# A change to a kernel

A Trainium2 kernel in raw Bass. Each change is traced through the code before it is run; then its result is given, and at the end why.

## The inputs

From the reference program:

~~~python
kernel_name = 'mk_gnn_resnorm_d1_gnn_r8_5285e3'
~~~

The reference program's inputs, by name, type and shape:

~~~text
x: float32 [6250, 128]
src: int32 [200000]
dst: int32 [200000]
L0_gnn_W1: float32 [128, 128]
L0_gnn_b1: float32 [128]
L0_gnn_g1: float32 [128]
L0_gnn_bt1: float32 [128]
L0_gnn_We1: float32 [256, 128]
L0_gnn_be1: float32 [128]
L0_gnn_We2: float32 [128, 1]
L0_gnn_be2: float32 [1]
L0_gnn_Wn1: float32 [128, 128]
L0_gnn_bn1: float32 [128]
L0_gnn_Wn2: float32 [128, 1]
L0_gnn_bn2: float32 [1]
L0_gnn_Wg: float32 [256, 128]
L0_gnn_bg: float32 [128]
L0_gnn_g2: float32 [128]
L0_gnn_bt2: float32 [128]
~~~

## The kernel

This version passes the check below. Parts that the changes do not touch are left out, as marked.

~~~python
import concourse.bass as bass
from concourse import mybir
from contextlib import ExitStack
def gnn_layer(nc, x, src, dst, W1, b1, g1, bt1, We1, be1, We2, be2, Wg, bg, g2, bt2, out):
    f32, bf16, i32, u32 = mybir.dt.float32, mybir.dt.bfloat16, mybir.dt.int32, mybir.dt.uint32
    ALU, ACT, AX = mybir.AluOpType, mybir.ActivationFunctionType, mybir.AxisListType.X
    ds = bass.ds
    P = 128
    EPS = 1e-5
    N, D = x.shape
    E = src.shape[0]
    BLOCKS = -(-N // P)
# ... lines 13 to 18 left out
    TILES = 4
# ... lines 20 to 22 left out
    GE = TILES * P
    GROUPS = -(-E // (GE * SLOTS)) * SLOTS
    RW = 2048
    RT, RG = RW // P, RW // GE
    ROWS = GROUPS * GE // RW
# ... lines 28 to 30 left out
    assert ROWS * RW == GROUPS * GE and 96 < ROWS <= P and FULL == ROWS - 1 and REST and 0 < FULL - EVEN < 16
    STAGED = HALF * TILES
    EDGE_TILES = GROUPS * TILES
    WINDOWS = 4
    NEAR = P // 2
    NEARS = BLOCKS * P // NEAR
# ... lines 37 to 54 left out
    GROUPS_OF = tuple(slice(TILE_OF[c] // TILES, (TILE_OF[c] + TILES_OF[c]) // TILES) for c in range(CHUNKS))
    CHUNK_TILES = sum(TILES_OF)
    CHUNK_GROUPS = CHUNK_TILES // TILES
    UNITS = BLOCKS + 1
    UNIT_TILES = sum(CAPS)
    HALVES = UNIT_TILES // 2
    SLOT_TILES = tuple(UNITS * cap for cap in CAPS)
# ... lines 62 to 67 left out
    DOUBLE_GROUPS = HALVES * (BLOCKS - 1) - UNIT_GROUPS
# ... lines 69 to 80 left out
    assert HALVES == 4 and max(PART_TILES) <= P and UNITS % max(PARTS_OF) == 0 and sum(PARTS_OF) == 4
    assert 0 <= DOUBLE_GROUPS < BLOCKS - 1 and FIRST_PAIR_GROUP >= FIRST_UNIT_GROUP + 4
    ctx = ExitStack()
    with ctx:
        def sb(name, shape, dt=f32):
            return ctx.enter_context(nc.sbuf_tensor(name, shape, dt))
        def sem(name):
            return ctx.enter_context(nc.semaphore(name))
        table = nc.dram_tensor("node_table", [(UNITS + 1) * P, 2 * D], f32)
        slot_rows = nc.dram_tensor("slot_rows", [2, UNITS * UNIT_TILES, P], bf16)
# ... lines 91 to 99 left out
        src_idx = sb("src_idx", [P, EDGE_TILES + SLOTS * TILES], i32)
        dst_in = sb("dst_in", [P, EDGE_TILES])
        region = sb("region", [P, SLOTS * TILES * 2 * D])
# ... lines 103 to 110 left out
        b_window = sb("b_window", [P, WINDOWS, 2, D], bf16)
        node_bc = sb("node_bc", [P, WINDOWS, GE], bf16)
        onehot = node_bc[:, WINDOWS - 1, :].rearrange("p (t n) -> p t n", n=P)
        onehotT = sb("onehotT", [P, 2, TILES, P], bf16)
        weighted = sb("weighted", [P, 2, TILES, NEAR])
        score = sb("score", [P, 2, TILES])
        weight = sb("weight", [P, 2, TILES])
        relu_dot = sb("relu_dot", [P, TILES, D], bf16)
        shifted = sb("shifted", [P, TILES])
# ... lines 120 to 194 left out
        ident_bf = sb("ident_bf", [P, P], bf16)
        iota_sb = sb("iota_sb", [P, SLOT_TILES[0]])
        iota_bf = sb("iota_bf", [P, P], bf16)
        earlier = sb("earlier", [P, P], bf16)
# ... lines 199 to 209 left out
        over = sb("over", [P, BLOCK_COUNTS + 1])
        bad = sb("bad", [P, 1])
        late = sb("late", [1, 1])
        any_bad = sb("any_bad", [1, 1])
        chunk_ok = sb("chunk_ok", [P, 1])
        bad_int = sb("bad_int", [1, 1], i32)
        chunk_first = sb("chunk_first", [P, CHUNKS])
        chunk_first_int = sb("chunk_first_int", [1, CHUNKS], i32)
        chunk_shift = sb("chunk_shift", [P, CHUNK_GROUPS])
        from_row = sb("from_row", [1, GROUPS], i32)
        chunk_window = sb("chunk_window", [P, CHUNKS, 3, D], bf16)
        unit_score = sb("unit_score", [P, 2, 2])
        unit_weight = sb("unit_weight", [P, 2, 2])
        shifts = sb("shifts", [P, NEARS + 2])
        eps = sb("eps", [P, 1])
        w1_sb = sb("w1_sb", [P, D])
        we1_sb = sb("we1_sb", [P, 2 * D])
        wg_sb = sb("wg_sb", [P, 2, D])
        b1_bc, be1_bc, we2_bc, g2_bc, bt2_bc = (sb(n, [P, D]) for n in ("b1_bc", "be1_bc", "we2_bc", "g2_bc", "bt2_bc"))
        g1_col, bt1_col, bg_col = (sb(n, [P, 1]) for n in ("g1_col", "bt1_col", "bg_col"))
        be2_bc = sb("be2_bc", [P, 1])
        least = sb("least", [P, RG])
        greatest = sb("greatest", [P, RG])
        first_int = sb("first_int", [P, RG], i32)
        span_int = sb("span_int", [P, RG], i32)
        first_row = sb("first_row", [1, LAG + GROUPS + B_AHEAD], i32)
        more_row = sb("more_row", [1, GROUPS], i32)
        most_more = sb("most_more", [1, 1], i32)
        last_window = sb("last_window", [1, GROUPS], i32)
        first_bc = sb("first_bc", [P, GROUPS])
        psum = ctx.enter_context(nc.psum_tensor("psum", [P, 4096], f32))
        BANK = 512
        ps_pair = [psum[:, 2 * i * BANK:2 * i * BANK + W] for i in range(4)]
        ps_x, ps_pre, ps_a, ps_h = ps_pair
        ps_b = [ps_pair[3], ps_pair[2]]
# ... lines 245 to 252 stand in the diff
        iota = iota_sb[:, 0:P]
        iota1 = iota_sb[:, 1:1 + P]
        ps_rank = psum[:, BANK:BANK + BATCH * BLOCKS]
        ps_count = psum[:, BANK:BANK + BLOCK_COUNTS + 1]
        SLOT_AT = (7 * BANK, 5 * BANK, 5 * BANK + 2 * SLOT_TILES[1])
        ps_slots = [psum[:, at:at + 2 * n] for at, n in zip(SLOT_AT, SLOT_TILES)]
        ps_slot_banks = [psum[:, 7 * BANK:7 * BANK + 2 * SLOT_TILES[0]], psum[:, 5 * BANK:5 * BANK + 2 * (SLOT_TILES[1] + SLOT_TILES[2])]]
        ps_slotsT = [psum[:, at:at + 2 * parts * P].rearrange("c (i n) -> c i n", n=P) for at, parts in zip((7 * BANK, 5 * BANK, 5 * BANK + 2 * P), PARTS_OF)]
        ps_unit = [psum[:, b * BANK:(b + 1) * BANK].rearrange("p (t f) -> p t f", f=2 * D) for b in (1, 5)]
        ps_chunk = psum[:, 7 * BANK:7 * BANK + CHUNKS * P].rearrange("p (c n) -> p c n", n=P)
        x_in = [sem(f"x_in{i}") for i in range(STEPS)]
        src_loaded = sem("src_loaded")
        dst_loaded = sem("dst_loaded")
        params_in = sem("params_in")
        late_params_in = sem("late_params_in")
        pads_set = sem("pads_set")
        spread_zeroed = sem("spread_zeroed")
        consts_zeroed = sem("consts_zeroed")
        consts_set = sem("consts_set")
        ident_bf_set = sem("ident_bf_set")
        src_cast = sem("src_cast")
        dst_cast = sem("dst_cast")
        cols_T = sem("cols_T")
        cols_out = sem("cols_out")
        extremes_set = sem("extremes_set")
        first_set = sem("first_set")
        span_set = sem("span_set")
        rows_in = sem("rows_in")
        bc_moved = sem("bc_moved")
        bc_in = sem("bc_in")
        more_set = sem("more_set")
        local_set = sem("local_set")
        xT_psum = sem("xT_psum")
        xT_set = sem("xT_set")
        pre_psum = sem("pre_psum")
# ... lines 288 to 328 left out
        weighted_set = sem("weighted_set")
        sum_psum = sem("sum_psum")
        aggr_set = sem("aggr_set")
        more = {n: sem("more_" + n) for n in ("staged", "gathered", "b_loaded", "shifted", "onehot", "onehotT_psum", "onehotT",
# ... lines 333 to 351 left out
        block_rest_set = sem("block_rest_set")
        block_mid_set = sem("block_mid_set")
        block_lo_set = sem("block_lo_set")
        onehot_row_set = sem("onehot_row_set")
# ... lines 356 to 374 left out
        turn_begun = sem("turn_begun")
# ... lines 376 to 396 left out
        def list_columns(n):
            q = n % 4
            return psum[:, BANK * q:BANK * q + 4 * ROWS].rearrange("q (j p) -> q j p", j=4)
# ... lines 400 to 403 left out
        def ring_a(slot):
            return ring[:, slot * TILES:(slot + 1) * TILES, 0:D]
        SPREAD = SORT_ROUNDS
        EDGE_ROUNDS = -(-EDGE_GROUPS // SLOTS)
        def counts(eng, r, base):
            held = {k: eng.snap(r * SLOTS + (k + LEAD + base * SLOTS), min_val=1, max_val=EDGE_GROUPS + LEAD) for k in range(-4, SLOTS)}
            return held.__getitem__
        def counts_of(r):
            return lambda k: r * SLOTS + k + LEAD
        def group_at(r, base, k):
            return r * SLOTS + (k + base * SLOTS + CHUNK_GROUPS)
        def windows_of(r):
            return [(r * 2 + j + 1) * 48 for j in range(2)]
        def windows_at(eng, r, base):
            return [eng.snap(r * 96 + (base * 2 + j + 1) * 48, min_val=48, max_val=96 * EDGE_ROUNDS) for j in range(2)]
        def absolute(g):
            return g + LEAD
        def unit_groups():
            g = FIRST_UNIT_GROUP
            for u in range(1, BLOCKS):
                doubled = u * DOUBLE_GROUPS // (BLOCKS - 1) - (u - 1) * DOUBLE_GROUPS // (BLOCKS - 1)
                for m in range(doubled, HALVES):
                    yield g, HALVES * u + m, doubled and m == 1
                    g += 1
        def pair_stage(g):
            if g < FIRST_PAIR_GROUP:
                return 0, -1
            return divmod(g - FIRST_PAIR_GROUP, PAIR_GROUPS)
        def chunk_of(t):
            return sum(t >= sum(CAPS[:c + 1]) for c in range(CHUNKS))
        def spread_onehot(eng, g_local, out_onehot):
            for half in range(2):
                last = eng.tensor_tensor(out_onehot[:, :, half * NEAR:(half + 1) * NEAR], iota[:, 0:NEAR].unsqueeze(1).to_broadcast([P, TILES, NEAR]),
                                         g_local.unsqueeze(2).to_broadcast([P, TILES, NEAR]), ALU.is_equal)
            return last
        def nodes_onehotT(eng, i, window):
# ... lines 440 to 455 stand in the diff
        def score_edges(eng, i):
            for t in range(TILES):
                last = eng.scalar_tensor_tensor(relu_dot[:, t, :], ps_z[i][:, t, :], 0.0, we2_bc[:, :], ALU.max, ALU.mult,
                                                accum_out=score[:, i, t:t + 1])
            return last
        def sigmoid_score(eng, i):
            return eng.activation(weight[:, i, :], score[:, i, :], ACT.Sigmoid, bias=be2_bc[:, 0:1])
        def weigh(eng, i, of):
            for t in range(TILES):
                last = eng.activation(weighted[:, i, t, :], of[:, t, 0:NEAR], ACT.Copy, scale=weight[:, i, t:t + 1])
            return last
        def sum_rows(eng, i, slot):
            for t in range(TILES):
                last = eng.matmul(ps_sum, ring[:, slot * TILES + t, D:2 * D], weighted[:, i, t, :], start=(t == 0), stop=(t == TILES - 1))
            return last
        def add_sums(eng, first):
            return eng.tensor_tensor(aggrT[:, ds(first, NEAR)], aggrT[:, ds(first, NEAR)], ps_sum, ALU.add)
        def rank_matmuls(eng, i):
            spread = ps_rank.rearrange("p (t j) -> p t j", j=BLOCKS)
            eng.matmul(spread, earlier[:, :], hi_onehot[i], start=True, stop=False)
            for t in range(1, BATCH):
                eng.matmul(spread[:, t:BATCH, :], ones_bf[:, :], hi_onehot[i][:, 0:BATCH - t, :], start=False, stop=False)
            return eng.matmul(spread, ones_bf[:, :], hi_sum[:, i, :].unsqueeze(1).to_broadcast([P, BATCH, BLOCKS]), start=False, stop=True)
        def place_tile(eng, c, i, batch, t, column):
            eng.tensor_scalar(at_slot[:, i, :], iota_bf[:, :], place_f[:, batch, 0, t:t + 1], None, ALU.is_equal)
            return eng.tensor_scalar(at_tile_word[:, i, 0:SLOT_TILES[c]], iota_sb[:, 0:SLOT_TILES[c]], place_f[:, batch, 1, t:t + 1],
                                     lo_dl_word[:, ds(column, 1)], ALU.is_equal, ALU.mult)
        def fill_slots(eng, c, i):
            return eng.matmul(ps_slots[c], at_slot[:, i, :], at_tile[:, i, 0:2 * SLOT_TILES[c]], start=False, stop=True, skip_group_check=True)
        def gather_unit(eng, u2, m):
            for t in range(2):
                tile = 2 * m + t
                c = slice(tile * P, (tile + 1) * P)
                for k in range(PIECES):
                    eng.matmul(ps_unit[m % 2][:, t, :], onehot_row[:, u2, 0, c], block_parts[:, u2, k, :], start=(k == 0), stop=False)
# ... lines 491 to 498 left out
        def h_of_unit(eng, q):
            return eng.activation(h_edge[:, q, :, :], ps_unit[q][:, :, D:2 * D], ACT.Copy)
        def weigh_unit(eng, q):
            for t in range(2):
                last = eng.activation(weighted_unit[:, q, t, :], ps_unit_onehot[:, t, :], ACT.Copy, scale=unit_weight[:, q, t:t + 1])
            return last
        def transpose_unit(eng, u2, m):
            for t in range(2):
                c = slice((2 * m + t) * P, (2 * m + t + 1) * P)
                last = eng.transpose(ps_unit_onehot[:, t, :], onehot_row[:, u2, 1, c], ident_bf[:, :])
# ... lines 509 to 529 left out
        def _(sp):
# ... lines 531 to 560 left out
            sp.sem_inc(slots_free, AHEAD)
# ... lines 562 to 572 left out
            for i in range(2):
                sp.dma_start(b_table[(BLOCKS + i) * P:(BLOCKS + i + 1) * P, :].rearrange("p (k f) -> p k f", k=3), onehot[:, 0:3, :]).then_inc(b_padded, 16)
            sp.dma_start(node_rows[ROWS:ROWS + 1, 0:B_AHEAD * GE].rearrange("o (a n) -> (o a) n", n=P), onehot[0:B_AHEAD * TILES, 0, :]).then_inc(b_padded, 16)
            sp.dma_start(table[BLOCKS * P:(UNITS + 1) * P, :].rearrange("(b p) f -> p b f", p=P),
# ... lines 577 to 582 left out
            def near_b(first, window, loaded):
                of_near = b_table[ds(first, NEAR), :].rearrange("p (k f) -> p k f", k=3)
                sp.dma_start(b_window[0:NEAR, window, :, :], of_near[:, 0:2, :]).then_inc(loaded, 16)
                sp.dma_start(b_window[NEAR:P, window, 0, :], of_near[:, 2, :]).then_inc(loaded, 16)
            def load_window(group, window):
                first = sp.value_load(first_row[0:1, ds(group + LAG, 1)], min_val=0, max_val=BIG)
                near_b(first, window, b_loaded[window])
                sp.dma_start(node_bc[:, window, :], node_flat[0:1, ds(group * GE, GE)].to_broadcast([P, GE])).then_inc(b_loaded[window], 16)
# ... lines 591 to 596 left out
            sp.sem_inc(groups_ready, LEAD - 1)
            for g in range(B_AHEAD):
                load_window(CHUNK_GROUPS + g, g)
            def load_slots(u):
                src_of = slot_rows[:, ds(u * UNIT_TILES, UNIT_TILES), :].rearrange("v c n -> v (c n)").unsqueeze(0)
                sp.dma_start(slot_bc, src_of.to_broadcast([P, 2, ROW])).then_inc(slot_bc_in, 16)
            def load_block(u):
                sp.dma_start(block_rows, table[ds(u * P, P), :]).then_inc(block_in, 16)
            def regular(r, base, k, at):
                sp.wait_ge(gathered[k], (r + (base + 1)) * (16 * TILES))
                sp.sem_inc(groups_ready, 1)
                if k % HALF == HALF - 1:
                    half = k // HALF
                    sp.dma_start(idx_stage[:, half, :],
                                 src_idx[:, ds((r + 1) * (SLOTS * TILES) + (base * SLOTS * TILES + CHUNK_TILES + half * STAGED), STAGED)]).then_inc(idx_staged[half], 16)
                sp.wait_ge(sum_psum, at(k + AHEAD - SLOTS))
                sp.sem_inc(slots_free, 1)
                sp.wait_ge(z_psum, at(k - 1))
                load_window(group_at(r, base, k + B_AHEAD), (k + B_AHEAD) % WINDOWS)
            sp.dma_start(block_rows, table[0:P, :]).then_inc(block_in, 16)
            sp.wait_ge(chunk_first_set, CHUNKS)
            for c in range(CHUNKS):
                chunk_node = sp.value_load(chunk_first_int[0:1, c:c + 1], min_val=0, max_val=BIG)
                sp.dma_start(chunk_window[:, c, :, :], b_table[ds(chunk_node, P), :].rearrange("p (k f) -> p k f", k=3)).then_inc(window_in, 16)
            with sp.Fori(0, SORT_ROUNDS) as r:
                at = counts(sp, r, 0)
                for k in range(SLOTS):
                    regular(r, 0, k, at)
            at = counts_of(SPREAD)
            for k in range(SLOTS):
                if k == 3:
                    sp.wait_ge(slots_set, 2 * CHUNKS)
                    for c in range(CHUNKS):
                        of_chunk = slot_rows[:, :, :].rearrange("v (i u t) n -> v i u t n", i=PARTS_OF[c], t=UNIT_TILES)[:, :, :, sum(CAPS[:c]):sum(CAPS[:c + 1]), :]
                        for v in range(2):
                            for i in range(PARTS_OF[c]):
                                sp.dma_start(of_chunk[v, i], slots_T[0:PART_TILES[c], PART_AT[c] + PARTS_OF[c] * v + i, :]).then_inc(rows_stored, 16)
                if k == 5:
# ... lines 635 to 657 stand in the diff
            for half in range(2):
                sp.wait_ge(idx_staged[half], 16 * (1 + len(range((half + 1) * HALF - 1, EDGE_GROUPS, SLOTS))))
            for j in range(WINDOWS):
                sp.wait_ge(b_loaded[j], 48 * len(range(j, EDGE_GROUPS + B_AHEAD, WINDOWS)))
            sp.wait_ge(more_set, 1)
            any_more = sp.value_load(most_more[0:1, 0:1], min_val=0, max_val=NEARS)
            with sp.If(any_more > 0):
                sp.wait_ge(edges_done, 1)
                done = sp.alloc_register("sp_done")
                sp.reg_mov(done, 1)
                sp.sem_inc(more["aggr"], 1)
                with sp.Fori(0, GROUPS) as g:
                    n = sp.snap(done, min_val=1, max_val=GROUPS * NEARS)
                    sp.wait_ge(more["aggr"], n)
                    sp.dma_start(idx_stage[:, 0, 0:TILES], src_idx[:, ds(g * TILES, TILES)]).then_inc(more["staged"], 16)
                    first = sp.value_load(first_row[0:1, ds(g + LAG, 1)], min_val=0, max_val=BIG)
                    last = sp.value_load(last_window[0:1, ds(g, 1)], min_val=2, max_val=NEARS)
                    start = sp.value_load(from_row[0:1, ds(g, 1)], min_val=0, max_val=1)
                    with sp.Fori(start, last) as w:
                        n = sp.snap(done, min_val=1, max_val=GROUPS * NEARS)
                        sp.wait_ge(more["aggr"], n)
                        at_node = sp.snap((first + w * NEAR).with_bounds(min_val=0, max_val=BIG + P))
                        near_b(at_node, 0, more["b_loaded"])
                        sp.reg_add(done, done, 1)
                sp.wait_ge(edges_done, 2)
                with sp.Fori(0, PAIRS) as p:
                    store_pair(p, p + (PAIRS + 1))
                sp.wait_ge(pair_stored, 16 * (2 * PAIRS + 1))
            sp.wait_ge(pair_stored, 16 * (PAIRS + 1))
            sp.wait_ge(out_set, 1)
            sp.dma_start(out_blocks[:, PAIR_BLOCK + 2 * PAIRS - 2:PAIR_BLOCK + 2 * PAIRS, :], pair_y).then_inc(stored, 16)
            b, n = REST_BLOCKS[1]
            sp.wait_ge(rest_step, REST_STEPS)
            sp.dma_start(out_blocks[:, b:BLOCKS - 1, :], h_all[:, b:BLOCKS - 1, :]).then_inc(stored, 16)
            sp.dma_start(out[(BLOCKS - 1) * P:N, :], h_all[0:LAST, BLOCKS - 1, :]).then_inc(stored, 16)
            sp.wait_ge(out_set, 2)
            sp.dma_start(rest_blocks(out_blocks, 0), rest_blocks(h_all, 0)).then_inc(stored, 16)
            sp.wait_ge(stored, 16 * 4)
        @block.gpsimd
        def _(pool):
            pool.memset(src_idx[:, EDGE_TILES:], 0).then_inc(consts_set, 1)
            pool.memset(ident[:, :], 0.0).then_inc(consts_zeroed, 1)
            pool.memset(eps[:, :], EPS).then_inc(consts_set, 1)
            pool.iota(iota_sb[:, :], pattern=[[1, SLOT_TILES[0]]], base=0, channel_multiplier=0,
                      allow_small_or_imprecise_dtypes=True).then_inc(consts_set, 1)
            pool.iota(shifts[:, :], pattern=[[NEAR, NEARS + 2]], base=0, channel_multiplier=0,
                      allow_small_or_imprecise_dtypes=True).then_inc(consts_set, 1)
            pool.wait_ge(consts_zeroed, 1)
            pool.affine_select(out=ident[:, :], in_=ident[:, :], compare_op=ALU.not_equal, fill=1.0,
                               base=0, pattern=[[-1, P]], channel_multiplier=1).then_inc(consts_set, 1)
            pool.memset(tri, 0.0).then_inc(consts_zeroed, 1)
            pool.iota(lane1[:, :], pattern=[[0, 1]], base=1, channel_multiplier=1,
                      allow_small_or_imprecise_dtypes=True).then_inc(chunk_step, 1)
            pool.iota(lane0[:, :], pattern=[[0, 1]], base=0, channel_multiplier=1,
                      allow_small_or_imprecise_dtypes=True).then_inc(chunk_step, 1)
            pool.wait_ge(consts_zeroed, 2)
# ... lines 714 to 719 stand in the diff
            pool.wait_ge(late_params_in, 16 * LATE_PARAMS)
            with pool.Fori(0, STEPS) as i:
                pool.wait_ge(xT_psum, i + 1)
                pool.tensor_tensor(steps(x_all, i), steps(x_all, i), step_bc(bt2_bc), ALU.add).then_inc(xb_set, 1)
            pool.wait_ge(table_stored, 32 * STEPS)
            pool.wait_ge(cols_T, 8)
            pool.wait_ge(local_rows_stored, 16)
            def gather_group(r, k):
                half, c = k // HALF, (k % HALF) * TILES
                if k % HALF == 0:
                    pool.wait_ge(idx_staged[half], (r + 1) * 16)
                pool.wait_ge(slots_free, r * SLOTS + (k + 1))
                pool.sem_inc(turn_begun, 1)
                for t in range(TILES):
                    pool.indirect_dma_start(
                        out=ring[:, k * TILES + t, :], out_offset=None, in_=table[:, :],
                        in_offset=bass.IndirectOffsetOnAxis(ap=idx_stage[:, half, c + t:c + t + 1].bitcast(u32), axis=0),
                    ).then_inc(gathered[k], 16)
            with pool.Fori(0, EDGE_GROUPS // SLOTS) as r:
                for k in range(SLOTS):
                    gather_group(r, k)
            for k in range(EDGE_GROUPS % SLOTS):
                gather_group(EDGE_GROUPS // SLOTS, k)
            pool.wait_ge(more_set, 1)
            any_more = pool.value_load(most_more[0:1, 0:1], min_val=0, max_val=NEARS)
            with pool.If(any_more > 0):
                with pool.Fori(0, GROUPS) as g:
                    pool.wait_ge(more["staged"], (g + 1) * 16)
                    pool.sem_inc(turn_begun, 1)
                    for t in range(TILES):
                        pool.indirect_dma_start(
                            out=ring[:, t, :], out_offset=None, in_=table[:, :],
                            in_offset=bass.IndirectOffsetOnAxis(ap=idx_stage[:, 0, t:t + 1].bitcast(u32), axis=0),
                        ).then_inc(more["gathered"], 16)
        @block.scalar
        def _(act):
# ... lines 756 to 763 left out
            act.activation(ident_bf[:, :], ident[:, :], ACT.Copy).then_inc(ident_bf_set, 1)
            def xT_out(i):
                act.wait_ge(xT_psum, i + 1)
                act.activation(xT[:, i % 2, :], ps_x, ACT.Copy).then_inc(xT_set, 1)
# ... lines 768 to 774 left out
            for turn in range(STEPS + 2):
# ... lines 776 to 785 left out
                if i >= 0:
                    act.wait_ge(h_psum, i + 1)
                    act.activation(at_step(h_all, i), grid(ps_h), ACT.Copy).then_inc(h_set, 1)
# ... lines 789 to 791 left out
                if turn == STEPS:
                    act.wait_ge(dst_loaded, 16 * LIST_DMAS)
                    act.activation(dst_rows_f, dst_rows, ACT.Copy).then_inc(dst_cast, 1)
            def middle(i):
                act.wait_ge(rest1_set, i + 1)
                act.activation(b_parts[:, i % B_STEPS, :, 2, :], grid(b_f[:, i % 2, :]), ACT.Copy).then_inc(mid_set, 1)
            for i in range(STEPS):
# ... lines 799 to 801 left out
                act.activation(b_parts[:, i % B_STEPS, :, 0, :], grid(ps_b[i % 2]), ACT.Copy).then_inc(hi_set, 1)
# ... lines 803 to 806 left out
            with act.Fori(0, STEPS) as i:
                act.activation(aggrT[:, ds(i * W, W)], hT_all[:, ds(i * W, W)], ACT.Copy, scale=-1.0).then_inc(aggr_begun, 1)
            act.wait_ge(late_params_in, 16 * LATE_PARAMS)
            act.preload_act_table(ACT.Sigmoid)
            act.sem_inc(weight_set, LEAD - 2)
            act.sem_inc(weighted_set, LEAD - 2)
            def weigh_group(at, k):
# ... lines 814 to 818 left out
                weigh(act, k % 2, ps_onehot).then_inc(weighted_set, 1)
# ... lines 820 to 823 left out
            def block_hi(u2):
                act.activation(block_parts[:, u2, 0, :], block_rows, ACT.Copy).then_inc(block_hi_set, 1)
            def block_mid(u2):
                act.activation(block_parts[:, u2, 1, :], block_rest, ACT.Copy).then_inc(block_mid_set, 1)
# ... lines 828 to 831 left out
            def slots_out(c):
                pairs = ps_slots[c].rearrange("p (c v) -> p v c", v=2)
                return act.activation(lo_dl_slots[c], pairs, ACT.Copy)
            at = counts_of(SPREAD)
            for k in range(SLOTS):
# ... lines 837 to 841 left out
                if k in (2, 3):
                    act.wait_ge(slotsT_psum, k - 1)
                    for c in ((0,), (1, 2))[k - 2]:
                        n = PART_TILES[c]
                        act.activation(slots_T[0:n, PART_AT[c]:PART_AT[c] + 2 * PARTS_OF[c], :], ps_slotsT[c][0:n], ACT.Copy).then_inc(slots_set, 1)
# ... lines 847 to 849 left out
                if k == 5:
                    act.wait_ge(block_rest_set, 1)
# ... lines 852 to 860 left out
            def next_block(s):
                u = s // HALVES + 1
                if s % HALVES == 1:
                    act.wait_ge(block_in, 16 * (u + 1))
                    act.wait_ge(unit_psum, HALVES * (u - 1) + 1)
                    block_hi(u % 2)
                if s % HALVES == 2:
                    act.wait_ge(block_rest_set, u + 1)
                    block_mid(u % 2)
            for s in range(HALVES):
# ... lines 871 to 875 left out
                act.activation(pair_gate, ps_tail[:, 0:2 * P], ACT.Sigmoid, bias=bg_col[:, 0:1]).then_inc(pair_gate_set, 1)
            def norm(of, h, to, t):
                return act.activation(to, h, ACT.Identity, bias=of["shift"][:, t:t + 1], scale=of["rstd"][:, t:t + 1])
            def pair_out(n, stored_n):
                act.wait_ge(pair_shift_set, n)
                act.wait_ge(pair_stored, stored_n)
                for t in range(2):
                    last = norm(pair_norm, pair_y[:, t, :], out_stage[:, t, :], 2 + t)
                last.then_inc(pair_staged, 1)
            def norm_pair(n, stored_n):
                pair_out(n, stored_n)
                for t in range(2):
                    last = norm(pair_norm, pair_h[:, t, :], pair_h[:, t, :], t)
                last.then_inc(pair_normed, 1)
            for g, s, doubled in unit_groups():
                p, stage = pair_stage(g)
                def unit_part():
                    if doubled:
                        h_out(s - 2)
                    h_out(s - 1)
                    if stage == 2:
                        pair_gates(p + 1)
                    if stage == 6:
                        norm_pair(p + 1, 16 * (p + 1))
                regular(g, absolute, unit_part)
                next_block(s)
            h_out(HALVES * BLOCKS - 1)
            weigh_group(absolute, EDGE_GROUPS - 1)
            act.wait_ge(more_set, 1)
            any_more = act.value_load(most_more[0:1, 0:1], min_val=0, max_val=NEARS)
            with act.If(any_more > 0):
                done = act.alloc_register("act_done")
                act.reg_mov(done, 1)
                with act.Fori(0, GROUPS) as g:
                    last = act.value_load(last_window[0:1, ds(g, 1)], min_val=2, max_val=NEARS)
                    start = act.value_load(from_row[0:1, ds(g, 1)], min_val=0, max_val=1)
# ... lines 912 to 918 stand in the diff
                        weigh(act, 0, onehot).then_inc(more["weighted"], 1)
                        act.reg_add(done, done, 1)
                with act.Fori(0, PAIRS) as p:
                    pair_gates(p + (PAIRS + 1))
                    norm_pair(p + (PAIRS + 1), p * 16 + 16 * (PAIRS + 1))
            for i, (b, n) in enumerate(REST_BLOCKS):
                act.wait_ge(gate_psum, i + 1)
                act.activation(rest_columns(gates, i), ps_rest_gate[i][:, 0:n * P], ACT.Sigmoid, bias=bg_col[:, 0:1]).then_inc(gate_set, 1)
            act.preload_act_table(ACT.Sqrt)
            def rest_deviations(turn, n):
                act.wait_ge(rest_mv_set, turn)
                act.activation(rest_norm["sd"][:, 0:n], rest_norm["mv"][:, 0:n, 1], ACT.Sqrt, bias=eps[:, 0:1]).then_inc(rest_sd_set, 1)
                act.wait_ge(rest_shift_set, turn)
            b, n = REST_BLOCKS[0]
            rest_deviations(1, REST_N + 2)
            for t in range(n):
                last = norm(rest_norm, h_all[:, b + t, :], h_all[:, b + t, :], t)
            last.then_inc(rest_normed, 1)
            for t in range(2):
                last = norm(rest_norm, pair_y[:, t, :], pair_y[:, t, :], REST_N + t)
            last.then_inc(out_set, 1)
            rest_deviations(2, REST_N)
            for t in range(n - 1):
                last = norm(rest_norm, h_all[:, b + t, :], h_all[:, b + t, :], t)
            last.then_inc(out_set, 1)
        @block.tensor
        def _(pe):
            pe.wait_ge(consts_set, 5)
            def transpose_list(n):
                rows = src_rows_f if n < 4 else dst_rows_f
                for j in range(4):
                    c = (4 * (n % 4) + j) * P
                    last = pe.transpose(list_columns(n)[:, j, :], rows[:, c:c + P], ident[0:ROWS, 0:ROWS])
                return last
            def transpose_x(i):
                pe.wait_ge(x_in[i], 16 if i < STEPS - 1 else 32)
# ... lines 955 to 993 left out
                if turn < STEPS:
                    product_x(turn)
                if turn == STEPS:
                    pe.wait_ge(src_cast, 1)
                    pe.wait_ge(pre_set, STEPS)
                    for n in range(4):
                        transpose_list(n).then_inc(cols_T, 1)
                if turn == STEPS + 1:
                    pe.wait_ge(dst_cast, 1)
                    for n in range(4, 8):
                        pe.wait_ge(cols_out, n - 3)
                        transpose_list(n).then_inc(cols_T, 1)
                if i >= 0:
                    transpose_h(i)
                    if i:
                        pe.wait_ge(a_set, i)
                    else:
                        pe.wait_ge(params_in, 16 * PARAMS)
                    product_h(i, ps_a, 0).then_inc(a_psum, 1)
            for i in range(STEPS):
                if i == 0:
                    pe.wait_ge(h_set, STEPS)
                elif i == 1:
                    pe.wait_ge(a_set, STEPS)
                else:
                    pe.wait_ge(rest1_set, i - 1)
                product_h(i, ps_b[i % 2], 1).then_inc(b_psum, 1)
            pe.sem_inc(onehot_psum, LEAD - 2)
            pe.sem_inc(sum_psum, LEAD - 3)
            pe.wait_ge(ident_bf_set, 1)
            pe.wait_ge(edge_ready, 1)
            def sum_group(at, k):
                pe.wait_ge(weighted_set, at(k))
                pe.wait_ge(aggr_set, at(k - 1))
                sum_rows(pe, k % 2, k % SLOTS).then_inc(sum_psum, 1)
            def regular(r, base, k, at, loaded, between=None, onehots=None):
# ... lines 1030 to 1036 stand in the diff
                pe.wait_ge(score_set, at(k - 2))
                pe.wait_ge(b_loaded[k % WINDOWS], loaded[k // WINDOWS])
                pe.wait_ge(onehotT_set, at(k))
                spread_b(pe, k % 2, k % WINDOWS).then_inc(z_psum, 1)
                sum_group(at, k - 2)
            pe.wait_ge(chunk_cols_set, 1)
            for bank in ps_slot_banks:
                last = pe.matmul(bank, ident_bf[:, :], node_bc[:, WINDOWS - 1, 0:bank.shape[1]], start=True, stop=True)
            last.then_inc(z_psum, LEAD - 1)
            for c in range(CHUNKS):
                with pe.Fori(0, RANK_ROUNDS[c]) as r:
                    base = FIRST_ROUND[c]
                    at = counts(pe, r, base)
                    loaded = windows_at(pe, r, base)
                    batch = [pe.snap(r * 2 + (2 * base + n), min_val=1, max_val=BATCHES) for n in (1, 2)]
                    sums = [pe.snap(r * 2 + (2 * base + n + c), min_val=1, max_val=BATCHES + CHUNKS) for n in (1, 2)]
                    for k in range(SLOTS):
                        j = k // 4
                        regular(r, base, k, at, loaded)
                        if k % 4 == 1:
                            pe.wait_ge(hi_onehot_set, batch[j])
                            pe.wait_ge(hi_sum_set, sums[j])
                            rank_matmuls(pe, j).then_inc(rank_psum, 1)
                        if k % 4 >= 2:
                            for i in range(FILL):
                                pe.wait_ge(tile_set, r * ROUND_TILES + (COLUMN_OF[c] + j * BATCH + (k % 4 - 2) * FILL + i + 1))
                                fill_slots(pe, c, i).then_inc(tile_psum, 1)
            at, loaded = counts_of(SPREAD), windows_of(SPREAD)
            for k in range(SLOTS):
                regular(SPREAD, 0, k, at, loaded)
                if k == 0:
                    pe.wait_ge(hi_sum_set, BATCHES + CHUNKS + 1)
                    pe.matmul(ps_count, ones_bf[:, :], hi_total[:, :], start=True, stop=True).then_inc(rank_psum, 1)
                if k in (1, 2):
                    pe.wait_ge(slots_set, (1, CHUNKS)[k - 1])
                    for c in ((0,), (1, 2))[k - 1]:
# ... lines 1073 to 1076 left out
                if k == 4:
                    pe.wait_ge(slots_set, 2 * CHUNKS)
                    pe.wait_ge(chunk_zeroed, 1)
                    pe.matmul(ps_chunk, ident_bf[:, :], weighted_unit[:, 0, :, :].rearrange("p t n -> p (t n)").bitcast(bf16)[:, 0:CHUNKS * P].rearrange("p (c n) -> p c n", n=P),
                              start=True, stop=True).then_inc(chunk_psum_zeroed, 1)
                    pe.wait_ge(window_in, 16 * CHUNKS)
            def gather(s):
                u = s // HALVES
                pe.wait_ge(block_lo_set, u + 1)
                pe.wait_ge(onehot_row_set, 2 * (u + 1))
                pe.wait_ge(unit_scored, s + 1)
                pe.wait_ge(h_edge_set, s + 1)
                gather_unit(pe, u % 2, s % HALVES).then_inc(unit_psum, 1)
            def onehots_of(s):
                pe.wait_ge(unit_weighted, s + 2)
                transpose_unit(pe, s // HALVES % 2, s % HALVES).then_inc(unit_onehot_psum, 1)
            def sum_half(s):
                pe.wait_ge(unit_weighted, s + 3)
                pe.wait_ge(h_edge_set, s + 3)
                sum_unit(pe, s % HALVES).then_inc(unit_summed, 1)
            pe.wait_ge(weighted_set, counts_of(SPREAD)(SLOTS - 2))
            for s in range(HALVES):
# ... lines 1099 to 1113 left out
            for g, s, doubled in unit_groups():
                p, stage = pair_stage(g)
                def unit_part():
                    if doubled:
# ... lines 1118 to 1133 left out
            onehots_of(HALVES * BLOCKS - 1)
            sum_half(HALVES * BLOCKS - 1)
# ... lines 1136 to 1143 left out
            with pe.If(any_more > 0):
                done = pe.alloc_register("pe_done")
                pe.reg_mov(done, 1)
                with pe.Fori(0, GROUPS) as g:
                    last = pe.value_load(last_window[0:1, ds(g, 1)], min_val=2, max_val=NEARS)
                    start = pe.value_load(from_row[0:1, ds(g, 1)], min_val=0, max_val=1)
                    with pe.Fori(start, last) as w:
                        n = pe.snap(done, min_val=1, max_val=GROUPS * NEARS)
                        pe.wait_ge(more["onehot"], n)
                        transpose_onehot(pe).then_inc(more["onehotT_psum"], 1)
                        pe.wait_ge(more["onehotT"], n)
                        pe.wait_ge(more["b_loaded"], n * 32)
                        spread_b(pe, 0, 0).then_inc(more["z_psum"], 1)
                        pe.wait_ge(more["weighted"], n)
                        sum_rows(pe, 0, 0).then_inc(more["sum_psum"], 1)
# ... lines 1159 to 1172 left out
        def _(dve):
# ... lines 1174 to 1202 left out
            for turn in range(STEPS + 2):
# ... lines 1204 to 1212 left out
                if turn == STEPS + 1:
                    dve.wait_ge(dst_loaded, 16 * LIST_DMAS)
                    by_group = dst_rows.rearrange("p (g e) -> p g e", e=GE)
# ... lines 1216 to 1220 left out
                    dve.tensor_tensor(local_rows.rearrange("p (g e) -> p g e", e=GE), by_group,
                                      least[0:ROWS, :].unsqueeze(2).to_broadcast([ROWS, RG, GE]), ALU.subtract).then_inc(extremes_set, 1)
# ... lines 1223 to 1272 left out
            dve.tensor_tensor(dl1.rearrange("p (g t) -> p g t", t=TILES), dst_in[:, 0:CHUNK_TILES].rearrange("p (g t) -> p g t", t=TILES),
                              chunk_shift[:, :].unsqueeze(2).to_broadcast([P, CHUNK_GROUPS, TILES]), ALU.add).then_inc(chunk_first_set, 1)
# ... lines 1275 to 1285 left out
            dve.memset(ring[:, (SLOTS - LAG) * TILES:, :], 0.0)
            dve.wait_ge(chunk_cols_set, 1)
            dve.memset(aggrT[:, BLOCKS * P:], 0.0)
            dve.memset(ps_z[1], 0.0)
            dve.memset(onehotT[:, 1], 0.0)
            dve.wait_ge(consts_set, 5)
            dve.tensor_scalar(lane_near[:, :], lane0[:, :], NEAR - 0.5, -float(NEAR), ALU.is_gt, ALU.mult).then_inc(chunk_cols_set, 1)
# ... lines 1293 to 1296 left out
            dve.sem_inc(edge_ready, 1)
            dve.sem_inc(onehotT_set, LEAD - 1)
            dve.sem_inc(z_added, LEAD - 2)
            dve.sem_inc(score_set, LEAD - 2)
            dve.wait_ge(aggr_begun, STEPS)
            dve.sem_inc(aggr_set, LEAD - 3)
# ... lines 1303 to 1353 left out
            dve.sem_inc(tile_psum, FILL)
# ... lines 1355 to 1380 left out
            def slots_onehot(u2, v):
                dve.tensor_scalar(onehot_row[:, u2, v], slot_bc[:, v], lane1[:, 0:1], None, ALU.is_equal).then_inc(onehot_row_set, 1)
            def rest_of_block(u2):
                dve.tensor_tensor(block_rest, block_rows, block_parts[:, u2, 0, :], ALU.subtract).then_inc(block_rest_set, 1)
# ... lines 1385 to 1432 left out
            dve.sem_inc(unit_scored, 2)
            dve.sem_inc(h_edge_set, 2)
            dve.sem_inc(unit_summed, 2)
            dve.sem_inc(unit_weighted, 2)
            def next_unit(s):
                u = s // HALVES + 1
                if s % HALVES == 1:
                    dve.wait_ge(slot_bc_in, 16 * (u + 1))
                    dve.wait_ge(unit_psum, HALVES * (u - 1) + 1)
                    slots_onehot(u % 2, 0)
                if s % HALVES == 2:
# ... lines 1444 to 1446 left out
                if s % HALVES == 3:
# ... lines 1448 to 1452 left out
            for s in range(HALVES):
                next_unit(s)
                score_half(s)
            def block_stats(t, h, to, step):
# ... lines 1457 to 1460 left out
                dve.sem_inc(turn_begun, 1)
# ... lines 1462 to 1487 left out
            def mix_pair(p, n, step):
# ... lines 1489 to 1491 left out
                dve.sem_inc(turn_begun, 1)
# ... lines 1493 to 1502 left out
            def scale_pair(p, n, step):
# ... lines 1504 to 1508 left out
                dve.sem_inc(turn_begun, 1)
# ... lines 1510 to 1512 left out
            for g, s, doubled in unit_groups():
# ... lines 1514 to 1531 left out
                if doubled:
# ... lines 1533 to 1538 left out
            dve.wait_ge(unit_summed, HALVES * BLOCKS + 2)
# ... lines 1540 to 1545 left out
            dve.sem_inc(edges_done, 1)
            any_more = dve.value_load(most_more[0:1, 0:1], min_val=0, max_val=NEARS)
            with dve.If(any_more > 0):
# ... lines 1549 to 1551 left out
                with dve.Fori(0, GROUPS) as g:
# ... lines 1553 to 1555 left out
                    with dve.Fori(start, last) as w:
                        n = dve.snap(done, min_val=1, max_val=GROUPS * NEARS)
                        dve.tensor_scalar(shifted[:, :], dst_in[:, ds(g * TILES, TILES)], shifts[:, ds(w, 1)], None, ALU.subtract).then_inc(more["shifted"], 1)
                        dve.wait_ge(more["shifted"], n)
                        spread_onehot(dve, shifted[:, :], onehot[:, :, :]).then_inc(more["onehot"], 1)
                        dve.wait_ge(more["z_psum"], n)
                        dve.wait_ge(more["gathered"], (g + 1) * (16 * TILES))
                        add_a(dve, 0, 0).then_inc(more["z_added"], 1)
                        dve.wait_ge(more["z_added"], n)
                        score_edges(dve, 0).then_inc(more["score"], 1)
                        dve.wait_ge(more["sum_psum"], n)
                        at_node = dve.snap((first + w * NEAR).with_bounds(min_val=0, max_val=BIG + P))
                        add_sums(dve, at_node).then_inc(more["aggr"], 1)
                        dve.wait_ge(more["aggr"], n + 1)
                        dve.reg_add(done, done, 1)
                dve.sem_inc(edges_done, 1)
# ... lines 1572 to 1581 left out
            dve.sem_inc(all_done, 1)
# ... lines 1583 to 1647 left out
~~~

## The check

Each version is built for the chip and then run in the instruction-level simulator with its race detector on. The run must end, and the outputs must be finite and agree with the reference within bounds. A version can fail by a data race, a semaphore race, a deadlock, NaN or inf, wrong values, a read of memory that it has not written, or a refusal by the build. The simulator fills memory that was never written with NaN and refuses most reads of bytes that still belong to an earlier tile. The race detector takes semaphore waits and drains, with what follows from them, as order. Queue order serves between TensorE's matmuls and transposes, except in the row-tile case below; on another engine it does not order a compute instruction's write after an earlier compute instruction's read, whatever the distance. It also counts as data races, when nothing orders them, two engines on one PSUM bank and 32-partition quadrant, reads included; two matmuls from different row tiles of one tiling mode into one bank and quadrant; and two Pool instructions in which different Q7 cores both read or both write the same 16 partitions, the cores being counted from each operand's start partition. A wait on an engine's compute instruction covers its earlier compute instructions. Most reads of SBUF or PSUM bytes last written under another tensor's name are refused, padding included.

## Change 1, to the kernel above

~~~diff
--- before.py
+++ after.py
@@ -245,8 +245,7 @@
         ps_tail = psum[:, 6 * BANK:7 * BANK]
         ps_rest_gate = [psum[:, b * BANK:(b + 1) * BANK] for b in (1, 5)]
         ps_rest_T = [psum[:, b * BANK:(b + 1) * BANK] for b in (2, 3)]
-        ps_onehot = psum[:, 0:BANK].bitcast(bf16)[:, 0:TILES * NEAR].rearrange("p (t n) -> p t n", n=NEAR)
-        ps_wide_onehot = psum[:, 0:BANK].bitcast(bf16)[:, 0:GE].rearrange("p (t n) -> p t n", n=P)
+        ps_onehot = psum[:, 0:BANK].bitcast(bf16)[:, 0:GE].rearrange("p (t n) -> p t n", n=P)
         ps_unit_onehot = psum[:, 0:BANK].bitcast(bf16)[:, GE:GE + 2 * P].rearrange("p (t n) -> p t n", n=P)
         ps_z = [psum[:, (2 + i) * BANK:(3 + i) * BANK].rearrange("p (t f) -> p t f", f=D) for i in range(2)]
         ps_sum = psum[:, 4 * BANK:4 * BANK + NEAR]
@@ -440,16 +439,16 @@
             return eng.tensor_scalar(onehotT[:, i, :, :].rearrange("p t n -> p (t n)"), node_bc[:, window, :], lane_near[:, 0:1], None, ALU.is_equal)
         def transpose_onehotT(eng, i):
             for t in range(TILES):
-                last = eng.transpose(ps_onehot[:, t, :], onehotT[0:NEAR, i, t, :], ident_bf[0:NEAR, 0:NEAR])
+                last = eng.transpose(ps_onehot[:, t, :], onehotT[:, i, t, :], ident_bf[:, :])
             return last
         def transpose_onehot(eng):
             for t in range(TILES):
-                last = eng.transpose(ps_wide_onehot[:, t, :], onehot[:, t, :], ident_bf[:, :])
+                last = eng.transpose(ps_onehot[:, t, :], onehot[:, t, :], ident_bf[:, :])
             return last
         def spread_b(eng, i, window):
             for t in range(TILES):
                 eng.matmul(ps_z[i][:, t, :], onehotT[:, i, t, :], b_window[:, window, 0, :], start=True, stop=False)
-                last = eng.matmul(ps_z[i][:, t, :], onehotT[0:NEAR, i, t, :], b_window[0:NEAR, window, 1, :], start=False, stop=True)
+                last = eng.matmul(ps_z[i][:, t, :], onehotT[:, i, t, :], b_window[:, window, 1, :], start=False, stop=True)
             return last
         def add_a(eng, i, slot):
             return eng.tensor_tensor(ps_z[i], ps_z[i], ring_a(slot), ALU.add)
@@ -635,23 +634,22 @@
                     sp.wait_ge(rows_stored, 16 * 2 * sum(PARTS_OF))
                     load_slots(0)
                 regular(SPREAD, 0, k, at)
-            sp.wait_ge(onehot_row_set, 2)
-            load_slots(1)
-            sp.wait_ge(block_rest_set, 1)
-            load_block(1)
+            def load_unit(u):
+                sp.wait_ge(onehot_row_set, 2 * u)
+                load_slots(u)
+                sp.wait_ge(block_rest_set, u)
+                load_block(u)
+            load_unit(1)
             out_blocks = out[0:(BLOCKS - 1) * P, :].rearrange("(b p) f -> p b f", p=P)
             def store_pair(p, n):
                 sp.wait_ge(pair_staged, n)
                 sp.dma_start(out_blocks[:, ds(p * 2 + (PAIR_BLOCK - 2), 2), :], out_stage).then_inc(pair_stored, 16)
             sp.sem_inc(pair_stored, 16)
+            load_unit(2)
             for g, s, doubled in unit_groups():
-                u = s // HALVES
-                if doubled or s % HALVES == 0:
-                    sp.wait_ge(onehot_row_set, 2 * (u + 1))
-                    load_slots(u + 1)
-                    sp.wait_ge(block_rest_set, u + 1)
-                    load_block(u + 1)
                 regular(g // SLOTS, 0, g % SLOTS, counts_of(g // SLOTS))
+                if s % HALVES == 3 and s // HALVES + 2 < UNITS:
+                    load_unit(s // HALVES + 2)
                 p, stage = pair_stage(g)
                 if stage == 6:
                     store_pair(p, p + 1)
@@ -714,6 +712,7 @@
             pool.affine_select(out=tri, in_=tri, compare_op=ALU.is_ge, fill=1.0,
                                base=0, pattern=[[-1, P]], channel_multiplier=1).then_inc(chunk_step, 1)
             pool.memset(weighted[:, :, :, :], 0.0)
+            pool.memset(b_window[:, :, :, :], 0.0)
             pool.memset(onehot[:, :, :], 0.0).then_inc(spread_zeroed, 1)
             pool.wait_ge(src_loaded, 16 * LIST_DMAS)
             pool.tensor_copy(src_rows_f, src_rows).then_inc(src_cast, 1)
@@ -912,7 +911,7 @@
                     with act.Fori(start, last) as w:
                         n = act.snap(done, min_val=1, max_val=GROUPS * NEARS)
                         act.wait_ge(more["onehotT_psum"], n)
-                        act.activation(onehotT[:, 0], ps_wide_onehot, ACT.Copy).then_inc(more["onehotT"], 1)
+                        act.activation(onehotT[:, 0], ps_onehot, ACT.Copy).then_inc(more["onehotT"], 1)
                         act.wait_ge(more["score"], n)
                         sigmoid_score(act, 0).then_inc(more["weight"], 1)
                         act.wait_ge(more["weight"], n)
@@ -1030,7 +1029,6 @@
                 if between:
                     between()
                 pe.wait_ge(weighted_set, at(k - 2))
-                pe.sem_inc(turn_begun, 1)
                 transpose_onehotT(pe, (k - 1) % 2).then_inc(onehot_psum, 1)
                 if onehots:
                     onehots()
~~~

### Trace

1. Hunks in order.
 - Views: `ps_onehot` changes from four 64-column bf16 tiles to four 128-column tiles in bank 0. `ps_wide_onehot` goes.
 - Helpers: `transpose_onehotT` reads all 128 partitions of `onehotT`, `transpose_onehot` writes the renamed view, and the second matmul of `spread_b` reads all 128 partitions of `onehotT` and of `b_window[:, window, 1, :]`.
 - SP: unit loads move into `load_unit`. `load_unit(2)` runs before the loop and later loads run after `regular`. Semaphores: `onehot_row_set`, `block_rest_set`, `slot_bc_in`, `block_in`.
 - Pool: a new memset of `b_window` before the memset of `onehot`.
 - ACT: the rare path reads `ps_onehot`.
 - PE: `pe.sem_inc(turn_begun, 1)` is removed.

2. PSUM ranges. `ps_onehot` is `[:, 0:GE]` with GE = 4 * 128 = 512 bf16, so bytes 0 to 1023 of bank 0. `ps_unit_onehot` is `[:, GE:GE + 2 * P]`, bytes 1024 to 1535. Do they overlap? They do not, and both fit in the 2048-byte bank. The old wide view occupied the same 1024 bytes. Bank and quadrants are those of the old view (all output partitions), so bank conflicts between engines are decided by the same waits.

3. Shapes of the regular transpose. The input `onehotT[:, i, t, :]` is [128, 128], `ident_bf[:, :]` is [128, 128] and the output `ps_onehot[:, t, :]` is [128, 128] bf16. The dtypes match. Each row is an even, unit-step run starting on a 4-byte boundary, where the Trainium skill's PSUM page puts each transposed element at its own address. The operand is legal.

4. What is in partitions 64 to 127 of `onehotT`? `nodes_onehotT` writes all partitions by comparing `node_bc` with `lane_near`. The printed first step is `lane_near = (lane0 > 63.5) * -64`. The addition of the lane is in unprinted lines, but the kernel's first `spread_b` matmul needs it: lanes 64 to 127 act as nodes 0 to 63, since `near_b` puts the third piece of the same 64 nodes there. The transposed columns 64 to 127 are thus a copy of columns 0 to 63. Does any reader take them? `weigh` reads `of[:, t, 0:NEAR]`, that is columns 0 to 63 of each 128-wide tile, and the view now carries the 128 stride. The weighted values are unchanged.

5. Is every byte of `onehotT` written before the first transpose? Slot 1 is cleared by `dve.memset(onehotT[:, 1], 0.0)` over all partitions before `dve.sem_inc(edge_ready, 1)`, and PE has `pe.wait_ge(edge_ready, 1)`. Slot 0 is written whole by `tensor_scalar`, whose `onehotT_set` PE awaits for `spread_b` one group before its transpose. The next DVE write of a slot already covers all partitions, so the waits that hold it for the lower half hold it for the upper half as well.

6. Values of `spread_b`. The first matmul adds piece 0 from partitions 0 to 63 and piece 2 from 64 to 127. The second used to add piece 1 over K = 64. Now it also adds `onehotT[64:128]` times `b_window[64:128, window, 1, :]`. Who writes those bytes? `near_b` writes `[0:NEAR, window, :, :]` and `[NEAR:P, window, 0, :]`, never the upper half of index 1. Only the new `pool.memset(b_window[:, :, :, :], 0.0)` does, for all four windows. The added term is a one-hot times zero, so it is 0. No later DMA dirties it.

7. Is that memset ordered? Pool issues it before `pool.memset(onehot[:, :, :], 0.0).then_inc(spread_zeroed, 1)`, and a wait on that instruction covers the earlier one. SP reads `onehot` by DMA into `b_table` and `node_rows` ahead of any `load_window`. The `spread_zeroed` wait for that read lies in unprinted lines, but the DMA needs it to read the zeros. So `near_b` follows the memset, and PE's `b_loaded` wait brings the order along to the read of the upper half. The rare path reuses window 0, whose upper half of index 1 is still zero. It waits `more["b_loaded"]` at `n * 32`, two DMAs per pass, unchanged.

8. Could `b_window` be live as scratch when the memset runs? It is a tensor of its own. Any alias in the unprinted views cannot be judged; the printed lines show none. Pool may write bf16 in SBUF, and size does not grow.

9. Rare path. `transpose_onehot` writes [128, 128] tiles into `ps_onehot`, and ACT copies [128, 4, 128] into `onehotT[:, 0]`. Shapes match, and the waits on `onehotT_psum` are kept. Both printed uses of the deleted name are replaced.

10. SP loads, first trips. Old order: `load_slots(1)` after 2, `load_block(1)` after 1, `pair_stored` increment, then in the first unit group (u = 1) waits of 4 and 2, loads of 2, and `regular`. New: `load_unit(1)` waits 2 and 1; `load_unit(2)` waits 4 and 2, then `regular`. The sequence is identical.

11. Middle trip. `unit_groups` gives m from `doubled` to 3, so each unit ends with s % 4 == 3 and begins with either m = 0 or the doubled m = 1. At the end of u = 2 the new code waits 8 and 4 and loads unit 4. The old code did that at the head of u = 3 with `2 * (u + 1)` = 8 and 4. Both lie between the same two `regular` calls. The last load is at u = UNITS - 3, loading UNITS - 1, and the guard stops u = UNITS - 2. The old last load was u + 1 with u = BLOCKS - 1, also UNITS - 1. Counts agree.

12. One order does change: when stage 6 falls on s % 4 == 3, the load now precedes `store_pair`. Can that deadlock? The load needs `onehot_row_set` 2(u + 2) and `block_rest_set` u + 2. DVE starts these in `next_unit` during unit u. Its slot one-hots need `slot_bc_in` 16 * (u + 2), the earlier load of unit u + 1, and `unit_psum`. ACT's stage 6 waits `pair_stored` at 16 * (p + 1), which counts the initial 16 and the p earlier stores, not the current one. Nothing printed on the path to the load needs the delayed store, and the store later finds `pair_staged` p + 1. No cycle forms.

13. The removed increment. Pool and DVE also increment `turn_begun`. Does anyone wait on it? No printed line does, and a count shared by three engines would hardly serve as one. The PE waits before it, `weighted_set` at k - 2 included, still stand before the transpose, and `onehot_psum` still rides on the last transpose. The order of bank 0 between ACT's read and PE's write is kept.

14. Weighing. No fault was met. The riskiest new access is PE's read of `b_window[64:128, window, 1, :]`, closed by the memset before `spread_zeroed`. What remains is unprinted: an alias of `b_window`, or a wait on `turn_begun`. The forecast is a pass.

Verdict before the run: it passes the check (chance of passing: 86 in 100).

### Result

The version passed the check. It also gave the right result on a Trainium2 chip.

## Why change 1 passed

A near version failed with a data race:

~~~text
RaceCondition: Serialization hazard (Pool instruction with Q7 core 4 writing SBUF partitions 64-79 then Pool instruction with Q7 core 0 writing SBUF partitions 64-79): the earlier instruction is Pool instruction #16 and engine Pool is only synchronized with Pool instructions through #12 when the current instruction issues; two Q7 cores both reading, or both writing, the same 16 SBUF partitions at the same time can corrupt data and hang the Pool engine (seen on trn2 hardware). Make the Pool engine wait for the earlier instruction's completion before it issues the current one.
Earlier instruction:
I-5353 :  PL Memset out=[dt.float32@weighted_set:[[512, 128], [1, 512]]] mode=Const constant=0 
[cut]
~~~

From that version to this one:

~~~diff
--- before.py
+++ after.py
@@ -713,5 +713,5 @@
                                base=0, pattern=[[-1, P]], channel_multiplier=1).then_inc(chunk_step, 1)
             pool.memset(weighted[:, :, :, :], 0.0)
-            pool.memset(b_window[NEAR:P, :, 1, :], 0.0)
+            pool.memset(b_window[:, :, :, :], 0.0)
             pool.memset(onehot[:, :, :], 0.0).then_inc(spread_zeroed, 1)
             pool.wait_ge(src_loaded, 16 * LIST_DMAS)
~~~

The second `spread_b` matmul now reads `b_window[:, window, 1, :]` on all 128 partitions, but `near_b` never writes index 1 on partitions 64 to 127. Zeros must come from the added Pool memset, which stands between `pool.memset(weighted[:, :, :, :], 0.0)` and `pool.memset(onehot[:, :, :], 0.0)` with no wait between them.

The rule comes from the check and the message: Q7 cores are counted from each operand's start partition, and two cores must not both write the same 16 partitions in unsynchronized Pool instructions. In the near version the memset starts at `NEAR` = 64, so core 0 writes partitions 64-79. Core 4 writes the same partitions for the `weighted` memset, which starts at 0. The message names that `weighted` memset, I-5353, as Pool instruction #16, while Pool is synchronized only through #12.

`pool.memset(b_window[:, :, :, :], 0.0)` starts at 0 like both neighbours, so core 4 serves 64-79 in all three and no two cores meet. The extra zeros, in the lower half and in index 0 of the upper half, are harmless: `near_b` overwrites them before PE's `b_loaded` wait. The memset is covered by the later `spread_zeroed` increment. The SP wait on it is not printed. The upper-half product is then a one-hot times zero.

The trace in hindsight. The forecast was right. Steps 6 and 7 decided it: they found the sole writer of the upper half of index 1 and its order before the reads. The trace never compared the start partitions of the new memset and its Pool neighbours, so step 14 leaves out the hazard that the near version met, though the rule was in the check. Step 4 rested on the unprinted end of `lane_near`, step 7 on an unprinted `spread_zeroed` wait, and steps 8 and 13 on unprinted aliases and waits. The pass settles those doubts for the simulator, on the paths that its run took. The chip gave the right result too, which does not show whether the rare path was taken.

To carry over. When a Pool memset is added among others with no wait between them, compare the operands' start partitions: a start at 64 beside a start at 0 whose operand also covers partitions 64-79 puts different Q7 cores on the same 16 partitions.
